# A change to a kernel

A Trainium2 kernel in raw Bass. Each change is traced through the code before it is run; then its result is given, and at the end why.

## The inputs

The reference program's inputs, by name, type and shape:

~~~text
x: float32 [32, 64, 512]
ctx_4096: float32 [32, 64, 512]
g_xattn: float32 [1]
g_ffn: float32 [1]
L0_xattn_Wq: float32 [32, 64]
L0_xattn_bq: float32 [32]
L0_xattn_Wk: float32 [32, 64]
L0_xattn_bk: float32 [32]
L0_xattn_Wv: float32 [64, 64]
L0_xattn_bv: float32 [64]
L0_xattn_gamma: float32 [1]
L0_ffn_w_gate: float32 [1376, 512]
L0_ffn_w_up: float32 [1376, 512]
L0_ffn_w_down: float32 [512, 1376]
L0_ffn_ri_in: int32 [512]
L0_ffn_ri_mid: int32 [1376]
~~~

## The kernel

This version passes the check below. Parts that the changes do not touch are left out, as marked.

~~~python
import math
from contextlib import ExitStack
import concourse.bass as bass
from concourse import mybir
ALU = mybir.AluOpType
ACT = mybir.ActivationFunctionType
AX_X = mybir.AxisListType.X
F32 = mybir.dt.float32
F16 = mybir.dt.float16
I32 = mybir.dt.int32
RMAX = bass.bass_isa.ReduceOp.max
P = 128
BLK = 16
FP8_MAX = 448.0
INT4_MAX = 7.0
SELECT = 128
SCALE_FLOOR = 1e-8
LN_EPS = 1e-5
# ... lines 19 to 25 left out
MAG_SCALE = 2.0 ** 20 * (1 - 2.0 ** -8)
MAG_LEAST = 1.5 * 2.0 ** -6
class Chain:
    def __init__(self, eng, sem, start, per_pass):
        self.eng, self.sem, self.start, self.per_pass, self.k = eng, sem, start, per_pass, 0
    def mark(self, ins):
        ins.then_inc(self.sem, 1)
        self.k += 1
        return self.start + self.k
    def step(self, ins):
        self.eng.wait_ge(self.sem, self.mark(ins))
    def wait(self):
        self.eng.wait_ge(self.sem, self.start + self.k)
    def close(self):
        assert self.k == self.per_pass, (self.k, self.per_pass)
def flamingo_block(nc, x, ctx_in, w_gu_t, w_down_t, wq_t, wk_t, wv_t, cols, ri_in, ri_mid, out):
    TOK, N = x.shape
    HID = w_down_t.shape[0]
    CH = wv_t.shape[0]
    QK = wq_t.shape[1]
    TILES = TOK // P
    NT = N // P
    IT = -(-HID // P)
    NB, HB = N // BLK, HID // BLK
# ... lines 50 to 52 left out
    PAIRS = TILES // 2
# ... lines 54 to 59 left out
    x1_scratch = nc.dram_tensor("x1_scratch", (TOK, N), F32, kind="Internal").ap()
    ctx = ExitStack()
    with ctx:
        def sb(name, shape, dt=F32):
            return ctx.enter_context(nc.sbuf_tensor(name, shape, dt))
        def sem(name):
            return ctx.enter_context(nc.semaphore(name))
        PS = ctx.enter_context(nc.psum_tensor("PS", [P, 8, 512], F32))
# ... lines 68 to 73 left out
        H = sb("H", [P, TILES * HID])
        XG = sb("XG", [P, NT * TOK])
        ident = sb("ident", [P, P])
        col = sb("col", [P, 8])
        idx_in = sb("idx_in", [P, NT], I32)
        idx_mid = sb("idx_mid", [P, IT], I32)
        wq2, wk2 = (XG[:, NT * TOK - 256 + 64 * i:NT * TOK - 192 + 64 * i] for i in range(2))
        wv2 = XG[:, NT * TOK - 128:NT * TOK]
        sc = sb("sc", [P, 32])
        T1, T1G, T1GBV, T2 = (sc[:, i:i + 1] for i in range(4))
        W_MAX, W_POW, W_UP, W_DOWN = (sc[:, 4 + 2 * i:6 + 2 * i] for i in range(4))
        A_G, A_RG, A_C1, A_OUT = (sc[:, 12 + i:13 + i] for i in range(4))
        H_G, H_RG, H_C1, H_OUT, H_LIM = (sc[:, 16 + i:17 + i] for i in range(5))
        A_MAX, H_MAX = sc[:, 22:23], sc[:, 23:24]
        NEG_LEAST, ROUND = sc[:, 28:29], sc[:, 29:30]
# ... lines 89 to 95 stand in the diff
        def cut(buf, n, taken={}):
            lo = taken.get(buf.name, 0)
            taken[buf.name] = lo + n
            assert lo + n <= buf.shape[1]
            return buf[:, lo:lo + n]
# ... lines 101 to 103 left out
        NWB = IT * 2 * NB + NT * HB
# ... lines 105 to 108 left out
        X = H[:, X0:]
        h_at = 0
        def in_h(n):
            nonlocal h_at
            h_at += n
            assert h_at <= X0
            return H[:, h_at - n:h_at]
# ... lines 116 to 119 left out
        z = [in_h(N) for _ in range(2)]
        on = [in_h(N) for _ in range(2)]
        xts = [in_h(N) for _ in range(4)]
        p_hi = [in_h(N).bitcast(F16) for _ in range(4)]
        p_lo = [in_h(N).bitcast(F16) for _ in range(4)]
        assert h_at <= IT * 2 * N
        h_at = IT * 2 * N
        q_st = [in_h(N // 2).bitcast(F16) for _ in range(4)]
# ... lines 128 to 133 stand in the diff
        v_hi = [cut(mixed, VW // 2 + 4).bitcast(F16) for _ in range(2)]
        v_lo = [cut(mixed, VW // 2 + 4).bitcast(F16) for _ in range(2)]
# ... lines 136 to 142 left out
        a_blk = sb("a_blk", [P, 4 * NB])
        at_hi = [mixed[:, i * NT * P // 2:(i + 1) * NT * P // 2].bitcast(F16) for i in range(2)]
        at_lo = [mixed[:, (2 + i) * NT * P // 2:(3 + i) * NT * P // 2].bitcast(F16) for i in range(2)]
        sg = [mixed[:, 2 * NT * P + 464 * i:2 * NT * P + 464 * (i + 1)] for i in range(2)]
        h_top = sb("h_top", [P, TILES])
        rc_tmp = ln[:, 0:HB]
        hA = [XG[:, i * HID:(i + 1) * HID] for i in range(4)]
        ATW = IT * P
        ht_hi = [qa_all[:, i * ATW // 2:(i + 1) * ATW // 2].bitcast(F16) for i in range(2)]
        ht_lo = [mixed[:, i * ATW // 2:(i + 1) * ATW // 2].bitcast(F16) for i in range(2)]
        y_out = [GT[:, i * N:(i + 1) * N] for i in range(2)]
        OUT_N = SELECT // BLK
        NORMAL = HID - SELECT
        MG = PS[:, 3:6, :].rearrange("p b c -> p (b c)")
# ... lines 157 to 195 left out
        w_lower = sem("w_lower")
        tanh_done = sem("tanh_done")
# ... lines 198 to 203 stand in the diff
        ctx_loaded = [sem(f"ctx_loaded{i}") for i in range(2)]
        xn_ready = [sem(f"xn_ready{i}") for i in range(2)]
        q_projected = sem("q_projected")
# ... lines 207 to 210 left out
        v_upper_ready = sem("v_upper_ready")
        v_lower_ready = sem("v_lower_ready")
# ... lines 213 to 228 left out
        z0_ready = [sem(f"z0_ready{i}") for i in range(2)]
# ... lines 230 to 239 stand in the diff
        a_scale_ready = sem("a_scale_ready")
# ... lines 241 to 246 stand in the diff
        a_constants = [sem(f"a_constants{i}") for i in range(2)]
# ... lines 248 to 280 left out
        def since(eng, sem, count):
            if not isinstance(count, int) or count > 0:
                eng.wait_ge(sem, count)
# ... lines 284 to 295 left out
        E = TILES // 2
# ... lines 297 to 304 left out
        def _(sp):
# ... lines 306 to 309 left out
            for h in range(2):
                lo, hi = h * CH, (h + 1) * CH
# ... lines 312 to 317 left out
            for it in range(IT):
                sp.wait_ge(w_quantised, NT + it + 1)
                sp.dma_start(wt_scratch[it * P:it * P + rows(it), :], wst[it][0:rows(it), :]).then_inc(gu_stored, 16)
            def load_ctx(ii, u):
                src = ctx_in[bass.ds(ii * (2 * P) + u * P, P), :]
# ... lines 323 to 325 left out
                sp.dma_start(ct[u], src).then_inc(ctx_loaded[u], 16)
            def stack(ii, u, b):
# ... lines 328 to 334 left out
                for dst, parts in ((q_st[n], (qh, qh, ql)), (k_st[n], (kh, kl, kh))):
                    for i, part in enumerate(parts):
                        sp.dma_start(dst[i * QK:(i + 1) * QK, :], part).then_inc(qk_stacked[n], 16)
            def store_x1(ii, u):
                made = ii + 1
                dst, src = x1_scratch[bass.ds(ii * (2 * P) + u * P, P), :], X[:, bass.ds(ii * (2 * N) + u * N, N)]
                since(sp, x1_ready[u], made)
                sp.dma_start(dst, src).then_inc(x1_stored, 16)
            def attention_pass(ii, ahead):
                for u in range(2):
                    i2, u2, a2 = later(ii, u, 2)
                    i3, u3, a3 = later(ii, u, 3)
                    if a2 <= ahead:
                        stack(i2, u2, 0)
                    if a3 <= ahead:
                        load_ctx(i3, u3)
                    if a2 <= ahead:
                        stack(i2, u2, 1)
# ... lines 353 to 359 stand in the diff
            for n in range(4):
                stack(0, n // 2, n % 2)
# ... lines 362 to 372 stand in the diff
            for u in range(2):
                sp.wait_ge(tokens_back[u], PAIRS)
            def output_pass(ii):
                for u in range(2):
                    since(sp, out_stored[u], ii * 16)
                    sp.dma_start(xg[u][:, :], x1_scratch[bass.ds(ii * (2 * P) + u * P, P), :]).then_inc(x1_loaded[u], 16)
                for u in range(2):
                    since(sp, out_ready[u], ii + 1)
                    sp.dma_start(out[bass.ds(ii * (2 * P) + u * P, P), :], xg[u][:, :]).then_inc(out_stored[u], 16)
# ... lines 382 to 384 left out
            for u in range(2):
                sp.wait_ge(out_stored[u], PAIRS * 16)
            for i in range(4):
                sp.wait_ge(x1t_stored[i], TILES // 4 * 16)
            sp.wait_ge(x1_stored, TILES * 16)
        @block.gpsimd
        def _(pool):
# ... lines 392 to 398 left out
            nc.gpsimd.memset(ident[:, :], 0.0).then_inc(ident_zeroed, 1)
# ... lines 400 to 460 left out
            def residual_base(ii, u):
                since(pool, z0_ready[u], ii + 1)
                since(pool, x1_ready[u], ii)
                nc.gpsimd.tensor_tensor(z[u], z0[u], X[:, bass.ds(ii * (2 * N) + u * N, N)],
                                        ALU.add).then_inc(z_ready[u], 1)
# ... lines 466 to 478 left out
            def gather_half(half):
                for i in range(4):
                    pool.wait_ge(x1t_stored[i], (half + 1) * PAIRS // 4 * 16)
                for jt in range(NT):
                    c = jt * TOK + half * HALF
                    pool.indirect_dma_start(XG[:, c:c + HALF], None, xt_scratch[half],
# ... lines 485 to 493 stand in the diff
                nc.gpsimd.tensor_copy(xg[u][:, :].rearrange("p (a t) -> p a t", a=NT),
                                      xg_v[:, :, bass.ds(ii * (2 * P) + u * P, P)]).then_inc(gathered_out[u], 1)
            def times_scale(ii, u):
                A = qa[0]
                since(pool, a_rounded[u], ii + 1)
                nc.gpsimd.tensor_tensor(blk(A), blk(A), bc(a_blk[:, u * NB:(u + 1) * NB], NB), ALU.mult).then_inc(a_rescaled[u], 1)
            def outliers_times_scale(tmp, done, count):
                o_res, o_s = tmp[:, 0:SELECT], tmp[:, 2 * SELECT:2 * SELECT + SELECT // BLK]
                nc.gpsimd.tensor_tensor(blk(o_res), blk(o_res), bc(o_s, SELECT // BLK), ALU.mult).then_inc(done, 1)
                since(pool, done, count)
            def add_outliers(ii, u):
# ... lines 505 to 508 left out
                nc.gpsimd.tensor_tensor(A[:, N - SELECT:N], A[:, N - SELECT:N], qa[1][:, 0:SELECT],
                                        ALU.add).then_inc(a_quantised[u], 1)
# ... lines 511 to 550 left out
            def down_pass(ii, ahead):
                for u in range(2):
                    i2, u2, a2 = later(ii, u, 2)
# ... lines 554 to 574 left out
        def _(pe):
# ... lines 576 to 624 left out
            def project_q(ii, u):
                since(pe, xn_ready[u], ii + 1)
                since(pe, v_upper_ready, ii * 2 + u - 1)
                since(pe, v_lower_ready, ii * 2 + u - 1)
                nc.tensor.matmul(PR[0:2 * QK, :], wq2[:, :], xn[u], start=True, stop=True).then_inc(q_projected, 1)
# ... lines 630 to 632 left out
            def project_v(ii, u, bank_of):
# ... lines 634 to 639 stand in the diff
                last.then_inc(v_projected, 1)
            def scores(ii, n, half):
# ... lines 642 to 646 left out
                for j in range(2):
                    nt = 2 * half + j
# ... lines 649 to 701 left out
            def attention_pass(ii, ahead):
                first = isinstance(ii, int) and ii == 0
                for n in range(4):
                    u, b, g = n // 2, n % 2, ii * 4 + n
                    i2, u2, a2 = later(ii, u, 2)
# ... lines 707 to 711 left out
                    more2 = n < 2 or ahead >= 1
# ... lines 713 to 719 stand in the diff
                        product_v(ipb, np_, 0)
# ... lines 721 to 725 left out
                        maxima_to_rows(i1b, n1, before)
# ... lines 727 to 732 stand in the diff
                        if a1 <= ahead:
                            project_v(i1, u1, (i2, u2) if a2 <= ahead else (ii, u))
                        if not (first and u == 0):
# ... lines 736 to 752 stand in the diff
            project_k(0, 0)
# ... lines 754 to 771 left out
            pe.wait_ge(w_upper, 3 * IT)
# ... lines 773 to 786 stand in the diff
                for jt in range(NT):
                    if isinstance(ii, int) and ii == 0:
# ... lines 789 to 792 left out
                    last = nc.tensor.transpose(PS[:, 4 + u, jt * P:(jt + 1) * P], tile, ident[:, :])
                last.then_inc(tokens_back[u], 1)
# ... lines 795 to 816 left out
            def gate_up_pass(ii, ahead):
                for u in range(2):
                    i1, u1, a1 = later(ii, u, 1)
                    i2, u2, a2 = later(ii, u, 2)
                    if a2 <= ahead:
                        gathered_back(i2, u2)
# ... lines 823 to 827 left out
                        a_transpose(i1, u1)
# ... lines 829 to 834 stand in the diff
                pe.wait_ge(silu_done[slot], PAIRS * 3)
                pe.wait_ge(h_ready[slot], PAIRS * 3)
# ... lines 837 to 875 left out
        def _(act):
# ... lines 877 to 909 left out
            def down_weights_upper(first, last):
                act.wait_ge(w_power, 1)
                for it in range(first, last):
                    r = rows(it)
                    act.wait_ge(w_back, it + 1)
                    nc.scalar.activation(wd_hi[0:r, it * N:(it + 1) * N], PS[0:r, 2 + it % 4, :], ACT.Identity,
                                         scale=W_UP[0:r, 1:2]).then_inc(w_upper, 1)
            def gate_up_weights_upper(first, last):
                for n in range(IT + first, IT + last):
# ... lines 919 to 921 left out
                    nc.scalar.activation(w_hi.rearrange("p (j w i) -> p j w i", j=NT, w=2)[:, :, w, it * P:it * P + r],
                                         PS[:, 2 + n % 4, :].rearrange("p (j i) -> p j i", j=NT)[:, :, 0:r], ACT.Identity,
                                         scale=W_UP[:, 0:1]).then_inc(w_upper, 1)
            def sqrt_var(k, lo, hi):
                act.wait_ge(ln_var, k)
                nc.scalar.activation(ln_a[:, lo:hi], var[:, lo:hi], ACT.Sqrt).then_inc(ln_root, 1)
            sqrt_var(1, 0, TILES)
            PR, RT = PS[:, 6, :], PS[:, 7, :]
            def normalise(ii, u):
                since(act, q_projected, ii * 2 + u - 1)
                t = ii * 2 + u
                nc.scalar.activation(xn[u], X[:, bass.ds(t * N, N)], ACT.Identity, scale=rstd[:, bass.ds(t, 1)],
                                     bias=nmr[:, bass.ds(t, 1)]).then_inc(xn_ready[u], 1)
# ... lines 935 to 950 left out
            def rows_out(ii, n):
# ... lines 952 to 954 left out
                nc.scalar.copy(q_st[n][r, :], RT[r, :]).then_inc(max_rows_stacked, 1)
            def exp(ii, n, half):
# ... lines 957 to 959 left out
                nc.scalar.activation(p32[half], PS[:, 2:4, :].rearrange("p b c -> p (b c)"), ACT.Exp).then_inc(exp_ready[half], 1)
            def p_upper(ii, n, half):
# ... lines 962 to 964 left out
                nc.scalar.copy(p_hi[2 * (n % 2) + half], p32[half]).then_inc(p_upper_ready[half], 1)
            def attention_pass(ii, ahead):
                for n in range(4):
                    u, b = n // 2, n % 2
                    i2, u2, a2 = later(ii, u, 2)
# ... lines 970 to 979 left out
                    elif a1 <= ahead:
                        residual_start(i1, u1)
                    exp(ii, n, 1)
                    if b == 0 and a2 <= ahead:
                        qk_upper(i2, u2)
# ... lines 985 to 1001 stand in the diff
            normalise(0, 0)
# ... lines 1003 to 1013 left out
            rows_out(0, 0)
# ... lines 1015 to 1024 stand in the diff
                products_read(act, ii, u)
                nc.scalar.copy(at_hi[u][:, :], PS[:, 6 + u, :]).then_inc(a_upper[u], 1)
            def silu(ii, n):
# ... lines 1028 to 1031 left out
                nc.scalar.activation(sg[slot][:, 0:w_n], PS[:, slot, 0:w_n], ACT.Silu,
                                     scale=A_OUT).then_inc(silu_done[slot], 1)
            def round_constant(dst, src):
                return nc.scalar.activation(dst, src, ACT.Relu, scale=ROUND_FP8, bias=NEG_LEAST)
            def a_constant(ii, u):
                since(act, a_exponents[u], ii + 1)
                round_constant(qa[2], qa[2]).then_inc(a_constants[u], 1)
            def gate_up_pass(ii, ahead):
# ... lines 1040 to 1045 stand in the diff
                    silu(ii, 3 * u + 1)
                    if a1 <= ahead:
                        a_hi(i1, u1)
# ... lines 1049 to 1056 stand in the diff
                since(act, h_divided[u], ii + 1)
                if u == 1:
                    since(act, h_kept, ii * 2 + 1)
                elif ii == 1:
                    since(act, h_kept, 2)
                elif ii > 1:
                    since(act, h_outliers, ii + 1)
                nc.scalar.activation(magnitudes(u), H[:, bass.ds(t * HID, HID)], ACT.Abs,
                                     scale=MAG_SCALE).then_inc(h_magnitudes, 1)
            def h_hi(ii, u):
# ... lines 1067 to 1070 left out
                nc.scalar.copy(ht_hi[u][0:r, FULL:FULL + P], HT[0:r, FULL:FULL + P]).then_inc(h_upper[u], 1)
            def y_scaled(ii, u):
                since(act, y_done[u], ii + 1)
                since(act, out_ready[u], ii)
                nc.scalar.activation(y_out[u], PS[:, 6 + u, :], ACT.Identity, scale=H_OUT).then_inc(y_scaled_ready, 1)
# ... lines 1076 to 1095 left out
        def _(dve):
            ts, tt, stt = nc.vector.tensor_scalar, nc.vector.tensor_tensor, nc.vector.scalar_tensor_tensor
            wv = Chain(dve, dve_steps, 0, 0)
            wv.step(nc.vector.memset(ws, 0.0))
            for k in range(len(w_items) + 2):
# ... lines 1101 to 1108 left out
                if k >= 2:
                    w0, r0, b00, nb0 = w_items[k - 2]
                    dve.wait_ge(w_rounded, k - 1)
                    stt(blk(w0), blk(rounded_w(k - 2)), -ROUND_INT, bc(ws[0:r0, b00:b00 + nb0], nb0), ALU.add, ALU.mult).then_inc(w_quantised, 1)
                if k < len(w_items):
# ... lines 1114 to 1116 left out
                    nc.vector.reciprocal(wr[0:r, b0:b0 + nb], s_k).then_inc(w_scaled, 1)
            dve.wait_ge(zeros_set, 1)
            nc.vector.reduce_max(W_MAX[:, 0:1], ws[:, 0:W1], AX_X)
            nc.vector.reduce_max(W_MAX[:, 1:2], ws[:, W1:NWB], AX_X).then_inc(w_max_rows, 1)
            dve.wait_ge(x_loaded, TILES * 16)
# ... lines 1122 to 1130 left out
            def gate_up_weights_lower(first, last):
                for n in range(IT + first, IT + last):
# ... lines 1133 to 1136 left out
                    stt(v(w_lo), PS[:, 2 + n % 4, :].rearrange("p (j i) -> p j i", j=NT)[:, :, 0:r], W_UP[:, 0:1],
                        v(w_hi), ALU.mult, ALU.subtract).then_inc(w_lower, 1)
# ... lines 1139 to 1161 stand in the diff
                stt(qk_hl[u][:, N:2 * N], PR, col[:, 4:5], qk_hl[u][:, 0:N], ALU.add,
                    ALU.subtract).then_inc(qk_lower_ready, 1)
            def v_lower(ii, u):
                since(dve, v_upper_ready, ii * 2 + u + 1)
                v = lambda a: a[:, 0:NT * 2 * (CH + 1)].rearrange("p (m c) -> p m c", c=CH + 1)[:, :, 0:CH]
                tt(v(v_lo[u]), PR.rearrange("p (m c) -> p m c", c=CH), v(v_hi[u]), ALU.subtract).then_inc(v_lower_ready, 1)
            def row_max(ii, n, half):
# ... lines 1169 to 1172 left out
                nc.vector.tensor_reduce(nmx[:, c:c + 2], PS[:, 0:2, :], AX_X, ALU.max, negate=True).then_inc(maxima_ready[half], 1)
            def batch_out(ii, n):
# ... lines 1175 to 1179 left out
                nc.vector.reciprocal(rs, o[:, :, CH:CH + 1]).then_inc(sums_inverted, 1)
                since(dve, sums_inverted, g + 1)
                tt(on[u].rearrange("p (n b c) -> p n b c", n=NT, b=2)[:, :, b, :], o[:, :, 0:CH],
                   rs.broadcast_to([P, NT, CH]), ALU.mult).then_inc(attn_normalised, 1)
            def residual(ii, u):
# ... lines 1185 to 1187 left out
                stt(X[:, bass.ds(t * N, N)], RT, T1G, z[u], ALU.mult, ALU.add).then_inc(x1_ready[u], 1)
            def p_lower(ii, n, half):
                g = ii * 4 + n
                slot = 2 * (n % 2) + half
                since(dve, p_upper_ready[half], g + 1)
                since(dve, pv_done[half], g - 1)
# ... lines 1194 to 1200 stand in the diff
                    u, b = n // 2, n % 2
                    i1, u1, a1 = later(ii, u, 1)
                    i2, u2, a2 = later(ii, u, 2)
# ... lines 1204 to 1210 left out
                    if stats_now:
                        since(dve, x1_ready[u_s], i_s + 1)
# ... lines 1213 to 1215 left out
                        p_lower(*((ii, n - 1) if n else (ii - 1, 3)), 1)
                    if not (first and n < 2):
# ... lines 1218 to 1223 stand in the diff
                        qk_lower(i2, u2)
                    if b == 1:
                        if a1 <= ahead:
                            v_lower(i1, u1)
# ... lines 1228 to 1253 stand in the diff
            wv.step(ts(W_DOWN, W_POW, 1.0 / W_TOP, None, ALU.mult))
            ts(W_UP, W_UP, W_TOP, None, ALU.mult).then_inc(w_power, 1)
# ... lines 1256 to 1270 left out
            row_max(0, 1, 1)
# ... lines 1272 to 1300 stand in the diff
            tt(A_OUT, A_G, W_DOWN[:, 0:1], ALU.mult).then_inc(a_scale_ready, 1)
# ... lines 1302 to 1304 left out
            def left_over(t, r, tmp, rounded, count):
                tt(tmp[:, 0:SELECT], t, r, ALU.subtract).then_inc(rounded, 1)
                dve.wait_ge(rounded, count)
            def second_quantisation(ch, s, tmp, done):
# ... lines 1309 to 1312 left out
                ch.wait()
                ch.mark(tt(o_s, o_s, s, ALU.mult))
                yield
                ch.wait()
                ch.mark(ts(o_s, o_s, 1.0 / FP8_MAX, SCALE_FLOOR, ALU.mult, ALU.max))
                yield
                ch.wait()
                ch.mark(nc.vector.reciprocal(o_rs, o_s))
                yield
                ch.wait()
                ch.mark(tt(o_rs, o_rs, s, ALU.mult))
                yield
                ch.wait()
                ch.mark(tt(blk(o_res), blk(o_res), bc(o_rs, OB_N), ALU.mult))
                yield
                ch.wait()
                ch.mark(ts(o_m.bitcast(I32), o_res.bitcast(I32), EXPONENT, None, ALU.bitwise_and))
                yield
                ch.wait()
                ch.mark(ts(o_m, o_m, ROUND_FP8, ROUND_FP8_LEAST, ALU.mult, ALU.max))
                yield
                ch.wait()
                ch.mark(tt(o_res, o_res, o_m, ALU.add))
# ... lines 1336 to 1349 stand in the diff
                if u == 1:
                    since(dve, a_quantised[0], ii + 1)
                else:
                    since(dve, a_quantised[1], ii)
                ch.step(tt(blk(t), blk(src), bc(rs_blk, NB), ALU.mult))
                ts(m.bitcast(I32), t.bitcast(I32), EXPONENT, None, ALU.bitwise_and).then_inc(a_exponents[u], 1)
                ch.close()
# ... lines 1357 to 1370 left out
            def a_lower(ii, u):
                since(dve, a_upper[u], ii + 1)
                products_read(dve, ii, u)
                tt(at_lo[u][:, :], PS[:, 6 + u, :], at_hi[u][:, :], ALU.subtract).then_inc(a_lower_ready[u], 1)
# ... lines 1375 to 1381 left out
            def hidden_max(ii, u):
# ... lines 1383 to 1389 left out
                ch.step(nc.vector.tensor_reduce(hb, blk(H[:, bass.ds(t * HID, HID)]), AX_X, ALU.max,
                                                apply_absolute_value=True))
                nc.vector.tensor_reduce(h_top[:, bass.ds(t, 1)], hb, AX_X, ALU.max).then_inc(h_top_ready, 1)
                return ch
            def hidden_reciprocals(ii, u, ch):
# ... lines 1395 to 1400 left out
                ts(hr, rc_tmp, FP8_MAX, None, ALU.mult).then_inc(h_inverted, 1)
            def gate_up_pass(ii, ahead):
                for u in range(2):
                    i1, u1, a1 = later(ii, u, 1)
                    i2, u2, a2 = later(ii, u, 2)
# ... lines 1406 to 1410 left out
                    elif not (isinstance(ii, int) and ii == 0):
                        hidden_reciprocals(ii - 1, 1, hidden_max(ii - 1, 1))
                    if a2 <= ahead:
                        scale_x(i2, u2)
                    hidden(ii, 3 * u + 1)
# ... lines 1416 to 1422 stand in the diff
            for i in range(4):
                dve.wait_ge(x1t_stored[i], TILES // 4 * 16)
            dve.wait_ge(x1_stored, TILES * 16)
            passes_ahead(dve, gate_up_pass)
            ch = hidden_max(PAIRS - 1, 1)
            dve.wait_ge(h_top_ready, TILES)
            nc.vector.reduce_max(sc[:, 26:27], h_top[:, :], AX_X).then_inc(h_max_rows, 1)
            hidden_reciprocals(PAIRS - 1, 1, ch)
            dve.wait_ge(h_inverted, TILES)
            for u in range(2):
                dve.wait_ge(tokens_back[u], PAIRS)
# ... lines 1434 to 1438 left out
            ts(rcp[:, 0:1, :], rcp[:, 0:1, :], H_LIM, None, ALU.min).then_inc(h_scales, 1)
            dve.wait_ge(h_scales, 1)
            tt(blk(H[:, 0:HID]), blk(H[:, 0:HID]), bc(XG[:, RCP:RCP + HB], HB), ALU.mult).then_inc(h_divided[0], 1)
            ts(rcp[:, 1:TILES, :], rcp[:, 1:TILES, :], H_LIM, None, ALU.min).then_inc(h_scales, 1)
# ... lines 1443 to 1445 left out
            ts(h_blk[:, :], h_blk[:, :], H_C1, SCALE_FLOOR, ALU.mult, ALU.max).then_inc(h_scales, 1)
# ... lines 1447 to 1464 left out
            def round_outliers(lo, n):
                hi, w, nb = lo + n, n * SELECT, n * OUT_N
# ... lines 1467 to 1494 left out
            def h_lower(ii, u, part):
# ... lines 1496 to 1498 left out
                lo, hi = part * 4 * P, min((part + 1) * 4 * P, HID // P * P)
                src = PS[:, part, :]
# ... lines 1501 to 1526 left out
def kernel(x, ctx_4096, g_xattn, g_ffn, L0_xattn_Wq, L0_xattn_bq, L0_xattn_Wk, L0_xattn_bk, L0_xattn_Wv,
# ... lines 1528 to 1531 left out
    B, C, N = x.shape
    HID = L0_ffn_w_down.shape[1]
# ... lines 1534 to 1563 left out
~~~

## The check

Each version is built for the chip and then run in the instruction-level simulator with its race detector on. The run must end, and the outputs must be finite and agree with the reference within bounds. A version can fail by a data race, a semaphore race, a deadlock, NaN or inf, wrong values, a read of memory that it has not written, or a refusal by the build. The simulator fills memory that was never written with NaN and refuses most reads of bytes that still belong to an earlier tile. The race detector takes semaphore waits and drains, with what follows from them, as order. Queue order serves between TensorE's matmuls and transposes, except in the row-tile case below; on another engine it does not order a compute instruction's write after an earlier compute instruction's read, whatever the distance. It also counts as data races, when nothing orders them, two engines on one PSUM bank and 32-partition quadrant, reads included; two matmuls from different row tiles of one tiling mode into one bank and quadrant; and two Pool instructions in which different Q7 cores both read or both write the same 16 partitions, the cores being counted from each operand's start partition. A wait on an engine's compute instruction covers its earlier compute instructions. Most reads of SBUF or PSUM bytes last written under another tensor's name are refused, padding included.

## Change 1, to the kernel above

~~~diff
--- before.py
+++ after.py
@@ -89,7 +89,6 @@
         ln = sb("ln", [P, 7 * TILES])
         mv = ln[:, 5 * TILES:7 * TILES]
         var, rstd, nmr, ln_a, ln_b = (ln[:, i * TILES:(i + 1) * TILES] for i in range(5))
-        a_max = sb("a_max", [P, TILES])
         xg = [sb(f"xg{i}", [P, N]) for i in range(2)]
         qa_all = sb("qa_all", [P, 3 * N])
         mixed = sb("mixed", [P, 2 * NT * P + 2 * 464])
@@ -128,6 +127,8 @@
         k_st = [in_h(N // 2).bitcast(F16) for _ in range(4)]
         assert h_at == IT * 2 * N + 4 * N
         stats = in_h(TILES * 6)
+        x1_flat = in_h(2 * TILES)
+        x1_ends = x1_flat.rearrange("p (e t) -> p e t", e=2)
         xn = [xg[i][:, :] for i in range(2)]
         ct = [cut(qa_all, N) for _ in range(2)]
         VW = NT * 2 * (CH + 1)
@@ -198,6 +199,9 @@
         ln_var = sem("ln_var")
         ln_root = sem("ln_root")
         ln_scales = sem("ln_scales")
+        A_TOPS = PS[:, 2, 0:P]
+        def x1_bank(t):
+            return PS[:, (6, 0, 1)[(t - 2) % 3] if t >= 2 else 6, :]
         block = ctx.enter_context(nc.Block())
         bc = lambda ap, nb: ap.rearrange("p (b o) -> p b o", o=1).broadcast_to([ap.shape[0], nb, BLK])
         blk = lambda ap: ap.rearrange("p (b e) -> p b e", e=BLK)
@@ -230,10 +234,8 @@
         z_ready = [sem(f"z_ready{i}") for i in range(2)]
         x1_ready = [sem(f"x1_ready{i}") for i in range(2)]
         x1_stored = sem("x1_stored")
-        x1_max_taken = sem("x1_max_taken")
-        x1_normalised = sem("x1_normalised")
         x1_transposed = sem("x1_transposed")
-        x1_staged = sem("x1_staged")
+        x1_staged = [sem(f"x1_staged{i}") for i in range(2)]
         x1t_stored = [sem(f"x1t_stored{i}") for i in range(4)]
         a_max_rows = sem("a_max_rows")
         a_max_all = sem("a_max_all")
@@ -241,6 +243,7 @@
         x_gathered = [sem(f"x_gathered{i}") for i in range(2)]
         gathered_out = [sem(f"gathered_out{i}") for i in range(2)]
         tokens_back = [sem(f"tokens_back{i}") for i in range(2)]
+        a_normalised = [sem(f"a_normalised{i}") for i in range(2)]
         scale_steps = sem("scale_steps")
         round_steps = sem("round_steps")
         a_exponents = [sem(f"a_exponents{i}") for i in range(2)]
@@ -353,7 +356,7 @@
                     if u == 1:
                         if ahead > 0:
                             store_x1(ii, 0)
-                    elif not (isinstance(ii, int) and ii == 0):
+                    elif ahead > 0 and not (isinstance(ii, int) and ii == 0):
                         store_x1(ii - 1, 1)
             load_ctx(0, 0)
             load_ctx(0, 1)
@@ -362,11 +365,13 @@
             load_ctx(1, 0)
             passes_ahead(sp, attention_pass)
             for t in range(TILES):
-                if t == E:
+                if t == 2:
+                    store_x1(PAIRS - 2, 1)
+                if t == E + 4:
                     store_x1(PAIRS - 1, 0)
                     store_x1(PAIRS - 1, 1)
-                sp.wait_ge(x1_staged, t + 1)
                 half, c = divmod(t * P, HALF)
+                sp.wait_ge(x1_staged[half], t % E + 1)
                 sp.dma_start(xt_scratch[half].rearrange("(a p) t -> p a t", p=P)[:, :, c:c + P],
                              xts[t % 4].rearrange("p (a t) -> p a t", a=NT)).then_inc(x1t_stored[t % 4], 16)
             sp.wait_ge(x1_stored, TILES * 16)
@@ -485,9 +490,7 @@
                                             bass.IndirectOffsetOnAxis(ap=idx_in[:, jt:jt + 1],
                                                                       axis=0)).then_inc(x_gathered[half], 16)
             gather_half(0)
-            pool.wait_ge(a_max_rows, 1)
-            nc.gpsimd.partition_all_reduce(A_MAX, sc[:, 25:26], P, RMAX).then_inc(a_max_all, 1)
-            pool.wait_ge(x1_transposed, TILES)
+            pool.wait_ge(q_projected, TILES)
             xg_v = XG[:, :].rearrange("p (a t) -> p a t", a=NT)
             def copy_out(ii, u):
                 since(pool, tokens_back[u], ii)
@@ -634,6 +637,8 @@
                 ik, uk = bank_of
                 since(pe, qk_upper_ready, ik * 2 + uk + 1)
                 since(pe, qk_lower_ready, ik * 2 + uk + 1)
+                if isinstance(ii, int) and ii * 2 + u == TILES - 1:
+                    pe.wait_ge(x1_staged[0], 2)
                 for mt in range(NT):
                     last = nc.tensor.matmul(PR[:, mt * P:(mt + 1) * P], ct[u][:, mt * P:(mt + 1) * P], wv2[:, :],
                                             start=True, stop=True)
@@ -713,7 +718,11 @@
                     more1 = n < 3 or ahead >= 1
                     if more2:
                         scores(i2b, n2, 0)
+                    if ahead == 0 and n == 0:
+                        x1_transpose(0)
                     scores_less_max(ii, n, 0)
+                    if ahead == 0 and n >= 2:
+                        x1_transpose(3 * n - 4)
                     if b == 0 and a2 <= ahead:
                         project_q(i2, u2)
                     if not (first and n == 0):
@@ -727,6 +736,8 @@
                     if more2:
                         scores(i2b, n2, 1)
                     scores_less_max(ii, n, 1)
+                    if ahead == 0 and n >= 2:
+                        x1_transpose(3 * n - 3)
                     if b == 0 and a2 <= ahead:
                         project_k(i2, u2)
                     if b == 1:
@@ -736,17 +747,24 @@
                             out_transpose(ip, up, g + 2 if more1 else g + 1)
                     if not (first and n == 0):
                         product_v(ipb, np_, 1)
+                    if ahead == 0 and n == 0:
+                        x1_transpose(1)
                     if ahead == 0 and n >= 2:
-                        x1_transpose(2 * n - 4)
-                        x1_transpose(2 * n - 3)
+                        x1_transpose(3 * n - 2)
             def x1_transpose(t):
-                pe.wait_ge(x1_normalised, t + 1)
-                if t >= 2:
-                    pe.wait_ge(x1_staged, t - 1)
-                else:
+                pe.wait_ge(x1_ready[t % 2], t // 2 + 1)
+                if t <= 2:
+                    pe.wait_ge(v_upper_ready, TILES if t == 2 else TILES - 1)
+                    pe.wait_ge(v_lower_ready, TILES if t == 2 else TILES - 1)
+                if t in (1, 2):
+                    pe.wait_ge(x1_staged[0], t)
+                elif t in (3, 4):
                     pe.wait_ge(maxima_ready[1], 4 * PAIRS)
+                elif t >= 5:
+                    pe.wait_ge(x1_staged[(t - 3) // E], (t - 3) % E + 1)
                 for nt in range(NT):
-                    last = nc.tensor.transpose(PS[:, t % 2, nt * P:(nt + 1) * P], xn[t % 2][:, nt * P:(nt + 1) * P], ident[:, :])
+                    last = nc.tensor.transpose(x1_bank(t)[:, nt * P:(nt + 1) * P], X[:, t * N + nt * P:t * N + (nt + 1) * P],
+                                               ident[:, :])
                 last.then_inc(x1_transposed, 1)
             down_weights_back(0, 4)
             project_q(0, 0)
@@ -773,14 +791,12 @@
             pe.wait_ge(w_lower, 3 * IT)
             passes_ahead(pe, attention_pass)
             product_v(PAIRS - 1, 3, 0)
-            x1_transpose(4)
+            for t in range(E, E + 3):
+                x1_transpose(t)
             product_v(PAIRS - 1, 3, 1)
-            x1_transpose(5)
+            x1_transpose(E + 3)
             pe.wait_ge(x1_ready[0], PAIRS)
             out_transpose(PAIRS - 1, 1, PAIRS * 4)
-            for t in range(6, TILES):
-                x1_transpose(t)
-            pe.wait_ge(x1_staged, TILES)
             def gathered_back(ii, u):
                 since(pe, gathered_out[u], ii)
                 since(pe, a_exponents[u], ii)
@@ -829,6 +845,11 @@
                     gate_up(ii, u, 2)
             gathered_back(0, 0)
             gathered_back(0, 1)
+            pe.wait_ge(a_max_rows, 1)
+            nc.tensor.transpose(A_TOPS, sc[:, 25:26].broadcast_to([P, P]), ident[:, :]).then_inc(a_max_all, 1)
+            for t in range(E + 4, TILES):
+                x1_transpose(t)
+            pe.wait_ge(x1_staged[1], E)
             a_transpose(0, 0)
             passes_ahead(pe, gate_up_pass)
             for slot in range(2):
@@ -985,17 +1006,10 @@
                     if b == 1 and a1 <= ahead:
                         v_upper(i1, u1)
                     p_upper(ii, n, 1)
-                    if ahead == 0:
-                        if n == 0:
-                            sqrt_var(2, 0, E)
-                        if n >= 2:
-                            x1_out(2 * n - 4)
-                            x1_out(2 * n - 3)
             def x1_out(t):
                 act.wait_ge(x1_transposed, t + 1)
-                if t >= 4:
-                    act.wait_ge(x1t_stored[t % 4], t // 4 * 16)
-                nc.scalar.copy(xts[t % 4], PS[:, t % 2, :]).then_inc(x1_staged, 1)
+                act.wait_ge(x1t_stored[t % 4], t // 4 * 16)
+                nc.scalar.copy(xts[t % 4], x1_bank(t)).then_inc(x1_staged[1], 1)
             act.wait_ge(constants_set, 11)
             act.wait_ge(ln_scales, 1)
             act.wait_ge(x_loaded, TILES * 16)
@@ -1015,10 +1029,20 @@
             gate_up_weights_upper(17, 22)
             residual_start(0, 0)
             passes_ahead(act, attention_pass)
-            for t in range(4, E):
+            nc.scalar.activation(ln_a[:, 0:1], rstd[:, 0:1], ACT.Sqrt)
+            for t in range(E, E + 4):
                 x1_out(t)
-            sqrt_var(3, E, TILES)
-            for t in range(E, TILES):
+            sqrt_var(2, 0, TILES)
+            def normalise_back(ii, u):
+                since(act, tokens_back[u], ii + 1)
+                t = ii * 2 + u
+                nc.scalar.activation(PS[:, 4 + u, :], PS[:, 4 + u, :], ACT.Identity, scale=rstd[:, bass.ds(t, 1)],
+                                     bias=nmr[:, bass.ds(t, 1)]).then_inc(a_normalised[u], 1)
+            act.wait_ge(ln_scales, 2)
+            normalise_back(0, 0)
+            x1_out(E + 4)
+            normalise_back(0, 1)
+            for t in range(E + 5, TILES):
                 x1_out(t)
             def a_hi(ii, u):
                 since(act, a_transposed[u], ii + 1)
@@ -1040,6 +1064,8 @@
                 for u in range(2):
                     i1, u1, a1 = later(ii, u, 1)
                     i2, u2, a2 = later(ii, u, 2)
+                    if a2 <= ahead:
+                        normalise_back(i2, u2)
                     silu(ii, 3 * u)
                     if a2 <= ahead:
                         a_constant(i2, u2)
@@ -1049,8 +1075,8 @@
                     silu(ii, 3 * u + 2)
             act.wait_ge(a_scale_ready, 1)
             a_constant(0, 0)
+            a_hi(0, 0)
             a_constant(0, 1)
-            a_hi(0, 0)
             passes_ahead(act, gate_up_pass)
             def h_magnitude(ii, u):
                 t = ii * 2 + u
@@ -1139,23 +1165,26 @@
             dve.wait_ge(tanh_done, 1)
             wv.step(tt(T1G, T1, col[:, 0:1], ALU.mult))
             wv.step(tt(T1GBV, T1G, col[:, 3:4], ALU.mult))
-            def layernorm_scales(k, lo, hi):
+            def aggregate(lo, hi):
                 for t in range(lo, hi):
                     last = nc.vector.bn_aggr(mv[:, 2 * t:2 * t + 2], stats[:, 6 * t:6 * t + 6])
-                wv.step(last)
-                m3 = mv[:, 2 * lo:2 * hi].rearrange("p (t s) -> p t s", s=2)
-                v, a, b, r = var[:, lo:hi], ln_a[:, lo:hi], ln_b[:, lo:hi], rstd[:, lo:hi]
-                ts(v, m3[:, :, 1], LN_EPS, None, ALU.add).then_inc(ln_var, 1)
+                return last
+            def variances():
+                ts(var, mv.rearrange("p (t s) -> p t s", s=2)[:, :, 1], LN_EPS, None, ALU.add).then_inc(ln_var, 1)
+            def layernorm_scales(k):
                 dve.wait_ge(ln_var, k)
                 dve.wait_ge(ln_root, k)
-                wv.step(nc.vector.reciprocal(r, a))
-                wv.step(tt(b, r, r, ALU.mult))
-                wv.step(tt(b, b, v, ALU.mult))
-                wv.step(ts(b, b, -0.5, 1.5, ALU.mult, ALU.add))
-                wv.step(tt(r, r, b, ALU.mult))
-                stt(nmr[:, lo:hi], m3[:, :, 0], -1.0, r, ALU.mult, ALU.mult).then_inc(ln_scales, 1)
+                wv.step(nc.vector.reciprocal(rstd, ln_a))
+                wv.step(tt(ln_b, rstd, rstd, ALU.mult))
+                wv.step(tt(ln_b, ln_b, var, ALU.mult))
+                wv.step(ts(ln_b, ln_b, -0.5, 1.5, ALU.mult, ALU.add))
+                wv.step(tt(rstd, rstd, ln_b, ALU.mult))
+                stt(nmr, mv.rearrange("p (t s) -> p t s", s=2)[:, :, 0], -1.0, rstd, ALU.mult,
+                    ALU.mult).then_inc(ln_scales, 1)
                 dve.wait_ge(ln_scales, k)
-            layernorm_scales(1, 0, TILES)
+            wv.step(aggregate(0, TILES))
+            variances()
+            layernorm_scales(1)
             PR, RT = PS[:, 6, :], PS[:, 7, :]
             def qk_lower(ii, u):
                 since(dve, qk_upper_ready, ii * 2 + u + 1)
@@ -1194,7 +1223,7 @@
                 tt(p_lo[slot], p32[half], p_hi[slot], ALU.subtract).then_inc(p_lower_ready[half], 1)
             def stats_x1(ii, u):
                 t = ii * 2 + u
-                nc.vector.bn_stats(stats[:, bass.ds(t * 6, 6)], X[:, bass.ds(t * N, N)])
+                return nc.vector.bn_stats(stats[:, bass.ds(t * 6, 6)], X[:, bass.ds(t * N, N)])
             def attention_pass(ii, ahead):
                 first = isinstance(ii, int) and ii == 0
                 for n in range(4):
@@ -1218,6 +1247,12 @@
                         batch_out(m2b, nm2)
                     if stats_now:
                         stats_x1(i_s, u_s)
+                    if ahead == 0:
+                        if n <= 1:
+                            x1_out(n)
+                        elif n == 2:
+                            x1_out(2)
+                            x1_out(3)
                     if more2:
                         row_max(i2b, n2, 1)
                     if b == 0 and a2 <= ahead:
@@ -1228,26 +1263,35 @@
                         if not (first and u == 0):
                             residual(ip, up)
                     if ahead == 0:
-                        if n == 0:
-                            layernorm_scales(2, 0, E)
                         if n == 1:
-                            dve.wait_ge(q_projected, TILES)
-                            normalise_x1(0)
-                            normalise_x1(1)
-                        if n >= 2:
-                            for t in (2 * n - 4, 2 * n - 3):
-                                max_x1(t)
-                                normalise_x1(t + 2)
-            def normalise_x1(t):
-                if t >= 2:
-                    dve.wait_ge(x1_transposed, t - 1)
-                    dve.wait_ge(x1_max_taken, t - 1)
-                ts(xn[t % 2], X[:, t * N:(t + 1) * N], rstd[:, t:t + 1], nmr[:, t:t + 1],
-                   ALU.mult, ALU.add).then_inc(x1_normalised, 1)
-            def max_x1(t):
-                dve.wait_ge(x1_normalised, t + 1)
-                nc.vector.tensor_reduce(a_max[:, t:t + 1], xn[t % 2], AX_X, ALU.max,
-                                        apply_absolute_value=True).then_inc(x1_max_taken, 1)
+                            extremes(0, 2)
+                        elif n == 2:
+                            x1_out(4)
+                            extremes(2, 5)
+                        elif n == 3:
+                            x1_out(5)
+                            since(dve, x1_ready[0], PAIRS)
+                            stats_x1(PAIRS - 1, 0)
+                            x1_out(6)
+                            extremes(5, 8)
+            CHAIN1 = 5
+            def block_tops(ii, u):
+                since(dve, a_normalised[u], ii + 1)
+                ch = Chain(dve, scale_steps, (ii * 2 + u) * CHAIN1, CHAIN1)
+                ch.mark(nc.vector.tensor_reduce(a_blk[:, (2 + u) * NB:(3 + u) * NB], blk(PS[:, 4 + u, :]), AX_X, ALU.max,
+                                                apply_absolute_value=True))
+                return ch
+            def x1_out(t):
+                dve.wait_ge(x1_transposed, t + 1)
+                if t >= 4:
+                    dve.wait_ge(x1t_stored[t % 4], t // 4 * 16)
+                nc.vector.tensor_copy(xts[t % 4], x1_bank(t)).then_inc(x1_staged[0], 1)
+            def extremes(lo, hi):
+                for u in range(2):
+                    dve.wait_ge(x1_ready[u], (hi - u + 1) // 2)
+                x1 = X[:, lo * N:hi * N].rearrange("p (t c) -> p t c", c=N)
+                nc.vector.tensor_reduce(x1_ends[:, 0, lo:hi], x1, AX_X, ALU.max)
+                return nc.vector.tensor_reduce(x1_ends[:, 1, lo:hi], x1, AX_X, ALU.min)
             dve.wait_ge(w_max_all, 1)
             wv.step(ts(W_POW.bitcast(I32), W_POW.bitcast(I32), EXPONENT, None, ALU.bitwise_and))
             wv.step(nc.vector.reciprocal(W_UP, W_POW))
@@ -1272,29 +1316,28 @@
             gate_up_weights_lower(19, 22)
             passes_ahead(dve, attention_pass)
             p_lower(PAIRS - 1, 3, 1)
+            x1_out(7)
             batch_out(PAIRS - 1, 2)
-            max_x1(4)
-            normalise_x1(6)
+            extremes(8, 11)
             batch_out(PAIRS - 1, 3)
-            max_x1(5)
-            normalise_x1(7)
+            extremes(11, 14)
+            aggregate(0, TILES - 1)
             residual(PAIRS - 1, 1)
             for u in range(2):
                 dve.wait_ge(x1_ready[u], PAIRS)
-            for t in range(TILES - 2, TILES):
-                last = nc.vector.bn_stats(stats[:, 6 * t:6 * t + 6], X[:, t * N:(t + 1) * N])
-            wv.step(last)
-            max_x1(6)
-            max_x1(7)
-            layernorm_scales(3, E, TILES)
-            normalise_x1(E)
-            for t in range(E + 1, TILES):
-                normalise_x1(t)
-                max_x1(t - 1)
-            max_x1(TILES - 1)
-            dve.wait_ge(x1_max_taken, TILES)
-            nc.vector.reduce_max(sc[:, 25:26], a_max[:, :], AX_X).then_inc(a_max_rows, 1)
+            wv.step(stats_x1(PAIRS - 1, 1))
+            wv.step(aggregate(TILES - 1, TILES))
+            variances()
+            wv.step(extremes(TILES - 2, TILES))
+            layernorm_scales(2)
+            x1_f = [a.rearrange("p (o t) -> p o t", o=1).broadcast_to([P, 2, TILES]) for a in (rstd, nmr)]
+            wv.step(tt(x1_ends, x1_ends, x1_f[0], ALU.mult))
+            wv.step(tt(x1_ends, x1_ends, x1_f[1], ALU.add))
+            nc.vector.tensor_reduce(sc[:, 25:26], x1_flat, AX_X, ALU.max,
+                                    apply_absolute_value=True).then_inc(a_max_rows, 1)
+            tops_00 = block_tops(0, 0)
             dve.wait_ge(a_max_all, 1)
+            wv.step(nc.vector.reduce_max(A_MAX, A_TOPS, AX_X))
             wv.step(ts(A_G, A_MAX, 1.0 / (FP8_MAX * 6.0), SCALE_FLOOR, ALU.mult, ALU.max))
             wv.step(nc.vector.reciprocal(A_RG, A_G))
             wv.step(ts(A_C1, A_RG, 1.0 / FP8_MAX, None, ALU.mult))
@@ -1336,14 +1379,12 @@
                 yield
                 ch.wait()
                 tt(o_res, o_res, o_m, ALU.subtract).then_inc(done, 1)
-            CHAIN1 = 5
-            def scale_x(ii, u):
-                ch = Chain(dve, scale_steps, (ii * 2 + u) * CHAIN1, CHAIN1)
+            def scale_x(ii, u, ch=None):
+                ch = ch or block_tops(ii, u)
+                ch.wait()
                 src = PS[:, 4 + u, :]
                 A, t, m = qa
                 s_blk, rs_blk = a_blk[:, u * NB:(u + 1) * NB], a_blk[:, (2 + u) * NB:(3 + u) * NB]
-                since(dve, tokens_back[u], ii + 1)
-                ch.step(nc.vector.tensor_reduce(rs_blk, blk(src), AX_X, ALU.max, apply_absolute_value=True))
                 ch.step(ts(s_blk, rs_blk, A_C1, SCALE_FLOOR, ALU.mult, ALU.max))
                 ch.step(ts(rs_blk, s_blk, A_G, None, ALU.mult))
                 ch.step(nc.vector.reciprocal(rs_blk, rs_blk))
@@ -1416,7 +1457,7 @@
                     if a1 <= ahead:
                         a_lower(i1, u1)
                     hidden(ii, 3 * u + 2)
-            scale_x(0, 0)
+            scale_x(0, 0, tops_00)
             round_x(0, 0)
             scale_x(0, 1)
             a_lower(0, 0)
~~~

### Trace

1. Hunks in order.
- `a_max` removed; `x1_flat`/`x1_ends` (2*TILES columns) cut from H after `stats`.
- `A_TOPS` on bank 2; `x1_bank(t)` uses bank 6 for t = 0, 1, 2, then 0, 1, 6 in turn.
- Semaphores: `x1_staged` becomes a pair, `a_normalised` pair is new, `x1_max_taken` and `x1_normalised` go.
- SP: last-pass stores move to t == 2 and t == E + 4; staged waits are per half.
- Pool: `partition_all_reduce` goes; the wait becomes `q_projected`.
- PE: `project_v` gets a staged wait; transposes read raw X; A_TOPS transpose; tiles E+4 and up after `gathered_back`.
- ACT: a dummy Sqrt, `x1_out` for the upper half, `normalise_back` in place on bank 4+u, also inside `gate_up_pass`; `a_hi(0, 0)` moves up.
- DVE: layernorm refactored, `x1_out` for the lower half, `extremes`, `block_tops`, `scale_x(ii, u, ch)`.

2. Sizes. `extremes(8, 11)`, `(11, 14)`, `(TILES - 2, TILES)` give TILES = 16, E = 8, PAIRS = 8. Ranges such as `gate_up_weights_upper(17, 22)` give 2*IT = 22, IT = 11, so HID lies in 1281..1408 and HB = HID // 16 is at least 80. sg's 464 times three pieces gives HID = 1392, HB = 87. `x1_flat` ends at 13312 + 96 + 32 = 13440. X0 is unseen.

3. Bank 6 in the last pass: can x1 tile 0 overwrite a live PR? `x1_transpose(0)` waits `v_upper_ready` and `v_lower_ready` at 15, and `project_v` of tile 14 had waited the q/k reads. Tile 1 waits staged 1. `project_v` of tile 15 waits `x1_staged[0]` at 2, and tile 2 waits the v counts at 16. Tiles 3 and 4 (banks 0, 1) wait `maxima_ready[1]` at 32. Tile 5 waits staged[0] at 3 (tile 2, bank 6), tile 11 staged[1] at 1 (tile 8), tile 15 staged[1] at 5 (tile 12). Each index matches the bank's previous tile.

4. Does this chain deadlock? DVE `x1_out(0)` at n = 0 needs `x1_transpose(0)`, early in PE's n = 0. `x1_out(1)` needs the transpose that ends PE's n = 0, and `project_v` comes at PE n = 1. `x1_out(4)` needs tile 0's store; SP's last attention pass stores nothing, so SP reaches t = 0. At t = 2 SP waits `x1_ready[1]` at 7, raised by the residual at DVE n = 1. Tile 10 needs `x1_out(7)`, which follows `p_lower(PAIRS - 1, 3, 1)`, not needing the later `product_v`. ACT's `x1_out(12)` needs PE past `a_max_rows`, which DVE raises before `block_tops(0, 0)`. No cycle appears.

5. xn aliases xg, and Pool's `copy_out` writes xg. xn is read by `project_q`; `pool.wait_ge(q_projected, TILES)` closes that. The tail of XG (wv2) is in half 1, whose gather waits on stores of tiles transposed after the last `project_v`.

6. A_TOPS: the transpose of `sc[:, 25:26].broadcast_to([P, P])` puts all 128 row maxima on every partition; `reduce_max` along the free axis gives the global maximum. Bank 2's last exp precedes PE's `product_v` inputs. The extremes are right as a bound: rstd is positive, so the affine of max and min brackets every value. The operands sit in legal memories.

7. Layernorm: `variances()` and `layernorm_scales(2)` meet `sqrt_var(2, 0, TILES)`. Stats of tile 14 are followed by `batch_out`'s wait on `sums_inverted`, a later DVE instruction, before `aggregate(0, TILES - 1)`. The dummy Sqrt reads rstd[:, 0:1]; DVE rewrites rstd only after `ln_root` 2, a later ACT instruction. Its ln_a write is ordered before ACT's own sqrt write by waits: `x1_out(11)` waits for `x1_transpose(11)`, which waits `x1_staged[1]` at 1, raised by `x1_out(8)` after the dummy.

8. `normalise_back` arithmetic: after `gathered_back`, bank 4+u has tokens on partitions, and the gather permutes features, so per-partition rstd and nmr are correct in principle. Bank reuse: the next `gathered_back` waits `a_exponents[u]`, after all DVE reads. `Chain` counts: one mark in `block_tops` plus four steps is 5.

9. How long must rstd and nmr now live? Formerly `normalise_x1` used them for the last time before the gate/up phase. Now `if a2 <= ahead: normalise_back(i2, u2)` reads `rstd[:, bass.ds(t, 1)]` and `nmr[:, bass.ds(t, 1)]` in `gate_up_pass`, tiles 2 to 15. Who else uses those bytes? `ln` is [P, 112]: var 0..15, rstd 16..31, nmr 32..47, ln_a 48..63, ln_b 64..79, mv 80..111. The unchanged line `rc_tmp = ln[:, 0:HB]` covers at least columns 0..79, all of rstd and nmr.

10. When is rc_tmp written? `hidden_reciprocals` ends with `ts(hr, rc_tmp, FP8_MAX, None, ALU.mult)`, so rc_tmp is filled just before it (the writing line is left out, but the operand must be produced per call). The visible `elif` calls it for (ii-1, 1) at u = 0 when ii > 0; the u = 1 arm, left out, must handle (ii, 0), as only (PAIRS-1, 1) remains after the loop.

11. By hand. Pass 0, u = 0: `normalise_back(1, 0)` reads column t = 2, intact. u = 1: `normalise_back(1, 1)`, t = 3, then silu; DVE runs hidden(0, 3), then reciprocals (0, 0) overwrite rstd and nmr. Pass 1, u = 0: `normalise_back(2, 0)`, t = 4, takes hidden-block values as scale and bias. All later tiles, 4 to 15, do the same.

12. Race or ordered? Read before write: hidden(ii, 3u) must stand before the if/elif, since `hidden(ii, 3 * u + 1)` follows it; it uses silu's output, issued on ACT after `normalise_back`, so its wait covers the read. Write before the next read: ACT's `a_constant(i2, u2)` in the same step waits `a_exponents`, raised by `scale_x` after `hidden_reciprocals` on DVE. In pass 0, u = 1 that is `a_exponents[1]` at 2, which covers the rc_tmp write before pass 1's read. In the last pass neither reads. The accesses are thus ordered, and the bytes were written under the same name `ln`, so no refused read.

13. Are the bad values finite? rc_tmp holds reciprocals of block scales derived from finite hidden maxima, and FP8_MAX multiplies it into hr, which the passing kernel keeps finite. Twelve of sixteen tiles are normalised with unrelated scale and bias, so the hidden layer is far off.

14. Weighing: the bank and semaphore rework closes throughout; the lifetime of rstd and nmr under rc_tmp does not, and it strikes on every schedule. A data race on `ln` is the second candidate, should the omitted waits be weaker than inferred; NaN or inf is third. The forecast is finite, wrong output from tile 4 on.

Verdict before the run: it gives wrong values (chance of passing: 4 in 100).

### Result

The version produced NaN or inf.

~~~text
NonfiniteError: mixed has 49258 nonfinite elements, 75.1617431640625%
~~~

## Trying a fix

Steps 9 to 11 found it: `rc_tmp` over `rstd` and `nmr`. The 49258 elements, 75.16 percent, imply 65536, likely one [P, N] fp16 `at_hi` in `mixed`, overflowed by foreign scales. Repair: separate the bytes; the dropped `a_max` pays for wider `ln`.

~~~diff
--- before.py
+++ after.py
@@ -87,7 +87,7 @@
         A_MAX, H_MAX = sc[:, 22:23], sc[:, 23:24]
         NEG_LEAST, ROUND = sc[:, 28:29], sc[:, 29:30]
-        ln = sb("ln", [P, 7 * TILES])
+        ln = sb("ln", [P, 8 * TILES])
         mv = ln[:, 5 * TILES:7 * TILES]
-        var, rstd, nmr, ln_a, ln_b = (ln[:, i * TILES:(i + 1) * TILES] for i in range(5))
+        rstd, nmr, var, ln_a, ln_b = (ln[:, i * TILES:(i + 1) * TILES] for i in range(5))
         xg = [sb(f"xg{i}", [P, N]) for i in range(2)]
         qa_all = sb("qa_all", [P, 3 * N])
@@ -147,5 +147,5 @@
         sg = [mixed[:, 2 * NT * P + 464 * i:2 * NT * P + 464 * (i + 1)] for i in range(2)]
         h_top = sb("h_top", [P, TILES])
-        rc_tmp = ln[:, 0:HB]
+        rc_tmp = ln[:, 2 * TILES:2 * TILES + HB]
         hA = [XG[:, i * HID:(i + 1) * HID] for i in range(4)]
         ATW = IT * P
~~~

`rstd` and `nmr` take columns 0 to 31 of `ln`; `rc_tmp` takes 32 to 117 of 128 and covers only `var`, `ln_a`, `ln_b` and `mv`, all dead after `layernorm_scales(2)`. The added TILES columns equal the removed `a_max`. What remains is a left-out line that slices `ln` directly, or a second fault behind the nonfinite values, such as a race later in the gate/up passes or a wrong maximum. A pass is likely but not sure. Chance of passing: 80 in 100.

The patched version passed the check.

The pass confirms that separating the bytes cures the fault, with no wait added and nothing of the change given up, though the patched version was not run on a chip. It does not confirm the fp16 overflow or that `at_hi` was the view. The forecast says `rc_tmp` "covers only `var`, `ln_a`, `ln_b` and `mv`"; columns 112 to 117 are new ones of `ln`. That left-out lines slice no moved columns was a guess.

## Why change 1 failed

The rule, from the code: bytes still to be read must not be reused. Before the change, `normalise_x1` had finished with `rstd` and `nmr` before the gate/up phase, so `rc_tmp` could lie over them.

The likely route to non-finite numbers is fp16 overflow. `A_G` is A_MAX / 2688, from correct extremes, so true values after `times_scale` stay within about 2688. A block maximum above roughly 24 A_MAX passes 65504. By the code, a chip would lose the same statistics.

The trace in hindsight. Steps 9 to 11 reached the cause; step 13 chose the wrong symptom, and step 14 took it over into the forecast. Step 13 argued that `rc_tmp` holds finite values, so the damage stays finite. It assumed without checking that finite scales give finite results downstream. The printed `.bitcast(F16)` on `at_hi`, with `A_C1` and `A_G` fixed by true maxima, shows only about 24-fold headroom. How large `rc_tmp` gets depends on a line left out, so overflow was a strong possibility to rank, not a certainty.

Step 2 took HB as 87 from the slot width 464, which is only an upper bound on a third of HID; the overlap needs no more than HB of at least 80. The race on `ln` that step 14 kept as second candidate was not reported; the patched version keeps `rstd` and `nmr` apart from `rc_tmp`, so it does not have it.

To carry over. When a change moves the last read of a statistic into a later phase, check every alias of its bytes that may be written before that read. When the wrong values feed an fp16 cast under a scale fixed from correct data, compute the headroom before forecasting finite errors.
